# A change to a kernel

A Trainium2 kernel in raw Bass. Each change is traced through the code before it is run; then its result is given, and at the end why.

## The inputs

From the reference program:

~~~python
kernel_name = 'mk_flamingo_gated_d1_seqx_r4_893e5c'
~~~

The reference program's inputs, by name, type and shape:

~~~text
x: float32 [4, 512, 512]
itok_BxS_13_99985: int32 [4, 512]
ctx_2048: float32 [4, 512, 512]
g_xattn: float32 [1]
g_ffn: float32 [1]
L0_ffn_gate_W: float32 [6, 512]
L0_ffn_W1: float32 [6, 512, 352]
L0_ffn_b1: float32 [6, 352]
L0_ffn_W2: float32 [6, 352, 512]
L0_ffn_b2: float32 [6, 512]
~~~

## The kernel

This version passes the check below. Parts that the changes do not touch are left out, as marked.

~~~python
from contextlib import ExitStack
import math
import concourse.bass as bass
from concourse import mybir
FP32 = mybir.dt.float32
FP32R = mybir.dt.float32r
BF16 = mybir.dt.bfloat16
FP16 = mybir.dt.float16
I32 = mybir.dt.int32
U32 = mybir.dt.uint32
U16 = mybir.dt.uint16
ALU = mybir.AluOpType
ACT = mybir.ActivationFunctionType
AX_X = mybir.AxisListType.X
P = 128
EPS = 1e-5
VOCAB = 25000
def at_least(engine, sem, value):
    if not (isinstance(value, int) and value <= 0):
        engine.wait_ge(sem, value)
def wait_apart(engine, sem, value, counted):
    engine.wait_ge(sem, value)
    if not isinstance(value, int):
        engine.sem_inc(counted, 1)
class Chain:
    def __init__(self, engine, sem, counted):
        self.engine, self.sem, self.counted, self.at = engine, sem, counted, 0
    def sign(self, ins):
        self.at = self.at + 1
        ins.then_inc(self.sem, 1)
        return self.at
    def wait(self, count, apart=False):
        if apart:
            wait_apart(self.engine, self.sem, count, self.counted)
        else:
            self.engine.wait_ge(self.sem, count)
    def run(self, ins, apart=False):
        self.wait(self.sign(ins), apart)
def flamingo_kernel(nc, x, ids, ctx, g_xattn, g_ffn, gate_w, w1, b1, w2, b2, out):
    B, S, D = x.shape
    E = ctx.shape[0]
    F1 = ctx.shape[1]
    NE, _, F2 = w1.shape
    N = B * S
    KD = D // P
    DS = D + 2
    KF1 = F1 // P
    IDC = N // P
    FIRST_BY_POOL = 3
    FAR = 1024.0
    AFTER_ROWS = E - 1
    WARM = (30, 10, 9)
    TILES = N // P + E - 1
    RING = 8
    AHEAD = 4
    TT = S // P
    EARLY = TT + E - 1
    PREP = TILES - 7
    PAIRED = range(E + 1, TILES)
    LATER = TILES - E
    TURNED = E + 3
    BY_ACT = (0, 1)
    BY_DVE = tuple(n for n in range(E * KD) if n not in BY_ACT)
    FC = -(-F2 // P)
    MA = F2 - (FC - 1) * P
    MB = P - MA
    LW = F2 - MB - (FC - 1) * P
    TABLES = KD + 2 * FC + 1
    ORDER = (tuple(range(FC)), (0, FC - 1, 1))
    REST = (FC - 1) * P
    W1N = KD * P + KD * REST
    WN = W1N + FC * D
    PARTS = [slice(0, KD * P), slice(KD * P, W1N), slice(W1N, WN)]
    EXPERT_IDS = VOCAB // E
# ... lines 75 to 77 left out
    x1_rows = nc.dram_tensor("x1_scratch", [N + TILES * P, DS], FP32, kind="Internal").ap()
    with ExitStack() as stack:
        def sb(name, shape, dt=FP32):
            return stack.enter_context(nc.sbuf_tensor(name, shape, dt))
        def sem(name):
            return stack.enter_context(nc.semaphore(name))
        banks = [stack.enter_context(nc.psum_tensor(f"bank{i}", [P, 512], FP32)) for i in range(8)]
        hT_ps, aT_ps, y_ps, z_ps = banks[0:4]
        t_ps, hid_ps, o_ps = banks[0:2], (z_ps, y_ps), banks[4:8]
# ... lines 87 to 100 left out
        act_last = sb("act_last", [P, S])
        X1B = TT * DS
        CTX = E * KD * F1 * 4
        FIRST = [TT * D * 4, 2 * S * 4, KD * S * 4, KD * S * 4, X1B * 4]
        region = (nc.sbuf_base + 31) // 32 * 32
        sb("region", [P, (2 * CTX + sum(FIRST)) // 4])
        def at(name, shape, dt, offset):
            return nc.alloc_sbuf_tensor_at(name, shape, dt, offset=region + offset)
# ... lines 109 to 124 left out
        def turned(j):
            return TURNED <= j < TILES
        def hT_of(j):
            return (hT1_hi, hT1_lo) if j == 1 or (turned(j) and j % 2) else (hT_hi, hT_lo)
        def hT_bank(j):
            return aT_ps if j == 1 else hT_ps
        def z_bank(j):
            return y_ps if j == 0 else z_ps
# ... lines 133 to 137 left out
        def x1_of(b, start, size):
            return (x1_even, x1_odd, x1_third)[b % 3][:, start:start + size]
        def by_dma(b):
            return 1 < b < B
        def mix_bank(b):
            return t_ps[1] if b else o_ps[0]
        def rest_of(tensor, start, stop):
            return tensor[:, PARTS[1]].rearrange("p (k f) -> p k f", k=KD)[:, :, start:stop]
        def part_of(tensor, piece, s=0):
            if piece == 1:
                return rest_of(tensor, 0, P + LW if s else REST)
            if piece == 0:
                return tensor[:, PARTS[0]].rearrange("p (k f) -> p k f", k=KD)
            return tensor[:, PARTS[2]]
        def h2T_of(b, k):
            place = slice((b % 2) * (KD * S) + k * S, (b % 2) * (KD * S) + (k + 1) * S)
            if b == 0:
                place = slice(k * S, (k + 1) * S)
                return h2T_hi0[:, place], h2T_lo0[:, place]
            return ctx_hi[:, place], ctx_lo[:, place]
# ... lines 158 to 169 left out
        def ring_place(r, start, size):
            return x_eighth[:, start:start + size] if r == RING - 1 else x_ring[:, r * DS + start:r * DS + start + size]
        used = [IDC * 2 * TILES // 2]
        def table(*shape):
            start = used[0]
            used[0] = start + math.prod(shape)
            assert used[0] <= WN - D
            flat = w_raw[0][:, start:used[0]]
            if len(shape) == 1:
                return flat
            return flat.rearrange("p (a b) -> p a b", b=shape[1])
# ... lines 181 to 214 left out
        DIGITS = 2
        tile_hot = w_raw[0][:, 0:IDC * DIGITS * LATER // 2].bitcast(FP16).rearrange("p (c g j) -> p c g j", g=DIGITS, j=LATER)
        slot_hot = w_raw[1][:, 0:IDC * P // 2].bitcast(FP16).rearrange("p (c s) -> p c s", s=P)
        FIRST_AT = IDC * P // 2
# ... lines 219 to 289 left out
        hid_done, gelu_done, a2_ready = sem("hid_done"), sem("gelu_done"), sem("a2_ready")
        pair_done, o_done, o_taken, out_stored = sem("pair_done"), sem("o_done"), sem("o_taken"), sem("out_stored")
        pads_made, waited = sem("pads_made"), sem("waited")
        b1_padded, masks_made = sem("b1_padded"), sem("masks_made")
        half_copied, folded = sem("half_copied"), sem("folded")
# ... lines 295 to 303 left out
        def b1_of(s, c, rows, e):
            place = (KD + s * FC + c) * NE
            return tables[rows, place:place + NE][:, bass.ds(e, 1)]
        def halves_of(b, t):
            if b == B - 1 and t == TT - 1:
                return [slice(0, D // 2), slice(D // 2, D)]
            return [slice(0, D)]
        def store_rows(engine, b, t, cols, taken):
            engine.wait_ge(o_taken, taken + 1)
            engine.dma_start(out.rearrange("b s d -> (b s) d")[b * S + t * P:b * S + (t + 1) * P, cols],
                             x1_of(b, t * DS + cols.start, cols.stop - cols.start)).then_inc(out_stored, 16)
        primed = (o_taken, out_stored, gelu_done, a2_ready)
        def wait_primed(engine, sem, value):
            engine.wait_ge(sem, value + 1)
        def wait_pair(engine, b, s):
            if s == 0:
                engine.wait_ge(pair_done, b + 1)
            else:
                engine.wait_ge(o_done, TT * (b + 1))
        @block.sync
        def _(sp):
# ... lines 325 to 331 left out
            def load_x1(b):
                for t in range(TT):
                    sp.dma_start(x1_of(b, t * DS, DS),
                                 x1_rows[bass.ds(b * S + t * P, P), :]).then_inc(x1_here[t], 16)
            def load_experts(b):
# ... lines 337 to 341 left out
                def w1_cols(e, start, stop):
                    return w1[bass.ds(e, 1), :, start:stop].rearrange("o (k p) f -> p (o k) f", p=P)
                def w2_rows(e, start, stop):
                    return w2[bass.ds(e, 1), start:stop].rearrange("o f d -> (o f) d")
                def w2_blocks(e, start):
                    return w2[bass.ds(e, 1), start:start + full].rearrange("o (c p) d -> p (o c) d", p=P)
# ... lines 348 to 359 left out
                sp.dma_start(part_of(second, 0), w1_cols(two, MB, MB + P)).then_inc(w1_here[1], 16)
                sp.dma_start(rest_of(second, 0, P + LW), w1_cols(two, MB + P, F2)).then_inc(w1_rest_here[1], 16)
                for e, rows in ((one, (64, 65, 96)), (two, (66, 67, 97))):
                    for row in rows:
                        sp.dma_start(b2_rows[row:row + 1, :], b2[bass.ds(e, 1), :]).then_inc(w2_here[1], 16)
                sp.dma_start(blocks[1], w2_blocks(two, MB)).then_inc(w2_here[1], 16)
                for half in range(2):
                    sp.dma_start(second[half * LW:(half + 1) * LW, last], w2_rows(two, F2 - LW, F2)).then_inc(w2_here[1], 16)
            def store(b):
                for t in range(TT):
                    store_rows(sp, b, t, halves_of(b, t)[0], TT * b + t + 1)
            def turn_row_words(js):
                for j in js:
                    sp.wait_ge(row_words_made, j - TURNED + 1)
                    sp.dma_start_transpose(row_words_T[:, j % 2], row_words[:, j % 2].rearrange("p g d -> p (g d)")).then_inc(
                        row_words_turned[j % 2], 16)
# ... lines 376 to 383 left out
            def turn_words(b):
                for t in range(TT):
                    sp.wait_ge(words_made, TT * (b - 2) + t + 1)
                    if t == 0:
                        at_least(sp, first_joined, 2 * (b - 2))
                    sp.dma_start_transpose(words_T[:, t], words[:, t].rearrange("p g d -> p (g d)")).then_inc(words_turned[t], 16)
# ... lines 390 to 407 left out
        def _(pool):
# ... lines 409 to 434 left out
            pool.wait_ge(masks_made, 6)
            pool.tensor_tensor(bias_mask[:, 0:2], bias_mask[:, 0:2], bias_mix[:, 0:2], ALU.add).then_inc(masks_made, 1)
            pool.wait_ge(pslot_done, 1)
            for c in range(FIRST_BY_POOL):
# ... lines 439 to 444 left out
            def gather(j, r):
                pool.indirect_dma_start(ring_place(r, 0, D), None, x_rows,
                                        bass.IndirectOffsetOnAxis(get_rows[:, j:j + 1], 0)).then_inc(gathered[r], 16)
            def inverse_root(j):
                pool.wait_ge(ve_ready, j + 1)
                pool.tensor_tensor(rstd1[:, :], ve1[:, :], half[:, 0:1],
                                   ALU.pow).then_inc(rstd_ready, 1)
            def scatter(j, r):
                pool.wait_ge(x1_ready, j + 1)
                deviation = ring_place(r, DS - 1, 1)
                chain.run(pool.tensor_tensor(deviation, deviation, half[:, 0:1], ALU.pow), apart=True)
                pool.indirect_dma_start(x1_rows, bass.IndirectOffsetOnAxis(put_rows[:, j:j + 1], 0),
                                        ring_place(r, 0, DS), None).then_inc(scattered[r], 16)
            def landed(j):
                pool.wait_ge(scattered[j % RING], 16 * (j // RING) + 16)
                pool.sem_inc(tiles_landed, 1)
# ... lines 461 to 466 left out
            def by_expert(values):
                return values.unsqueeze(2).to_broadcast([P, E, IDC])
# ... lines 469 to 481 left out
            run(pool.tensor_tensor(ahead[:, :], jump[:, 0, :], jump[:, 1, :], ALU.add))
            pool.tensor_tensor(ptile[:, :], own_tile[:, :], ahead[:, :], ALU.add).then_inc(ptile_made, 1)
            inverse_root(E - 1)
            pool.wait_ge(routed, 2)
# ... lines 486 to 493 left out
            def exponents(b):
                pool.wait_ge(neg_max_ready, b + 1)
                pool.tensor_tensor(expo[:, :], euler[:, :], logit[:, :], ALU.pow).then_inc(expo_done, 1)
# ... lines 497 to 513 left out
            def round_w2(b):
                pool.wait_ge(w2_here[1], 16 * W2_DMAS[1] * (b + 1))
                wait_pair(pool, b - 1, 1)
                pool.tensor_copy(part_of(w_hi[1], 2, 1), part_of(w_raw[1], 2, 1)).then_inc(w2_rounded, 1)
            def join_first(b):
                pool.wait_ge(hid_done, 2 * FC * (b - 1))
                pool.wait_ge(words_turned[0], 16 * (b - 1))
                wait_primed(pool, a2_ready, 2 * FC * (b - 1) + 2)
                to = joined[b % 2][:, :].bitcast(U16).rearrange("p (k s g) -> p g k s", k=KD, g=2)
                for g in range(2):
                    pool.tensor_copy(to[:, g, :, 0:P], words_T[:, 0, g * KD:(g + 1) * KD]).then_inc(first_joined, 1)
# ... lines 525 to 530 left out
        def _(dve):
# ... lines 532 to 551 left out
            with nc.allow_low_precision(reason="counts up to the number of columns are exact in bfloat16"):
                dve.tensor_reduce(rowcnt[:, :], member[:, :, :], AX_X, ALU.add).then_inc(rowcnt_done, 1)
            flat = member[:, :, :].rearrange("p e c -> p (e c)")
            run(dve.tensor_tensor_scan(scan0[:, 1:1 + E * IDC], ones[:, 0:E * IDC], flat, 0.0, ALU.mult, ALU.add))
# ... lines 556 to 558 left out
            SHIFT = P.bit_length() - 1
            def by_expert(values):
                return values.unsqueeze(2).to_broadcast([P, E, IDC])
# ... lines 562 to 588 left out
            run(dve.tensor_tensor(ntile[:, E:2 * E], ntile[:, E:2 * E], ntile[:, 0:E], ALU.subtract))
            dve.tensor_tensor_scan(ends[:, :], ones[:, 0:2 * E], ntile[:, :], float(E), ALU.mult, ALU.add).then_inc(ext_made, 1)
            def rows_of(place, bank, size, signal):
                run(dve.scalar_tensor_tensor(unused[:, place], bank[:, size:2 * size], 1.0, slot[:, place], ALU.subtract, ALU.mult))
                run(dve.tensor_tensor(rows_f[:, place], bank[:, 0:size], unused[:, place], ALU.subtract))
                dve.tensor_scalar(get_rows[:, place], rows_f[:, place], float(N - 1), None, ALU.min).then_inc(signal, 1)
                dve.tensor_copy(put_rows[:, place], rows_f[:, place]).then_inc(signal, 1)
# ... lines 596 to 602 left out
            def ring_row(j, start, size):
                return ring_place(j % RING, start, size)
            def rows_statistics(j):
                dve.wait_ge(gathered[j % RING], 16 * (j // RING) + 16)
                run(dve.bn_stats(stats1[:, :], ring_row(j, 0, D)), apart=True)
                run(dve.bn_aggr(mv1[:, :], stats1[:, :]))
                dve.tensor_scalar(ve1[:, :], mv1[:, 1:2], EPS, None, ALU.add).then_inc(ve_ready, 1)
            def add(j, bank):
                dve.wait_ge(y_done, j + 1)
                place = ring_row(j, 0, D)
                dve.scalar_tensor_tensor(place, bank[:, :], tg[:, 0:1], place, ALU.mult, ALU.add).then_inc(y_taken, 1)
            def statistics(j):
                wait_apart(dve, y_taken, j + 1, waited)
                run(dve.bn_stats(stats2[:, :], ring_row(j, 0, D)), apart=True)
                run(dve.bn_aggr(mv2[:, :], stats2[:, :]))
                dve.tensor_tensor(ring_row(j, D, 2), mv2[:, :], eps_row[:, :], ALU.add).then_inc(x1_ready, 1)
            def residual(j, bank=y_ps):
                add(j, bank)
                statistics(j)
            def normalise(j):
                dve.wait_ge(rstd_ready, j + 1)
                at_least(dve, hT_done, min(j, TURNED))
                at_least(dve, row_words_made, j - TURNED)
                dve.tensor_scalar(h[:, :], ring_row(j, 0, D), mv1[:, 0:1], rstd1[:, :],
                                  ALU.subtract, ALU.mult).then_inc(h_ready, 1)
            def h_low(j):
                dve.wait_ge(hT_hi_done, j + 1)
                hi, lo = hT_of(j)
                source = hT_joined[j % 2] if turned(j) else hT_bank(j)
                dve.tensor_tensor(lo[:, :, :].rearrange("p k t -> p (k t)"), source[:, :],
                                  hi[:, :, :].rearrange("p k t -> p (k t)").bitcast(FP32),
                                  ALU.subtract).then_inc(hT_lo_done, 1)
            def a_low(j, bank=aT_ps, hi=aT_hi, lo=aT_lo):
                dve.wait_ge(aT_hi_done, j + 1)
                dve.tensor_tensor(lo[:, :, :].rearrange("p k t -> p (k t)"), bank[:, :],
                                  hi[:, :, :].rearrange("p k t -> p (k t)").bitcast(FP32),
                                  ALU.subtract).then_inc(aT_lo_done, 1)
            def up(j):
                dve.wait_ge(silu_done, j + 1)
                dve.tensor_tensor(a[:, :], z_bank(j)[:, :], a[:, :], ALU.mult).then_inc(a_ready, 1)
            def ctx_low(n):
                dve.wait_ge(ctx_hi_done, n + 1)
                dve.tensor_tensor(ctx_lo[:, n * F1:(n + 1) * F1], o_ps[n % 4][:, :],
                                  ctx_hi[:, n * F1:(n + 1) * F1].bitcast(FP32), ALU.subtract).then_inc(ctx_lo_done, 1)
# ... lines 647 to 682 left out
            chain.wait(ended_by)
            dve.scalar_tensor_tensor(te_i[:, :], ended[:, :, E - 1], -float(E), te[:, :], ALU.mult, ALU.add).then_inc(te_made, 1)
            residual(0)
            ctx_low(14)
# ... lines 687 to 689 left out
            def row_step(j, between=None):
                add(j - 2, y_ps)
                a_low(j - 1)
                if between:
# ... lines 694 to 702 left out
            for j in range(2, PREP):
# ... lines 704 to 707 left out
                if j == TURNED - 2:
                    add(j - 2, y_ps)
                    normalise(TURNED)
                    rows_statistics(j + 3)
# ... lines 712 to 716 left out
                if j in PAIRED or j + 1 in PAIRED:
                    if j not in PAIRED:
                        normalise(j + 1)
                    add(j - 2, y_ps)
                    rows_statistics(j + 2)
                    statistics(j - 2)
# ... lines 723 to 734 left out
            def ffn_normalise(b, ts=range(TT)):
                at_least(dve, h2T_done, KD * min(b, 2))
                at_least(dve, words_made, TT * (b - 2))
                for t in ts:
                    dve.wait_ge(x1_here[t], 16 * b + 16)
                    dve.tensor_scalar(h2[:, t * D:(t + 1) * D], x1_of(b, t * DS, D), x1_of(b, t * DS + D, 1),
                                      x1_of(b, t * DS + D + 1, 1), ALU.subtract, ALU.mult).then_inc(h2_ready, 1)
            def ffn_h_low(b, banks, ks=range(KD)):
                for k in ks:
                    dve.wait_ge(h2T_hi_done, KD * b + k + 1)
                    hi, lo = h2T_of(b, k)
                    turned = joined[b % 2][:, k * S:(k + 1) * S] if by_dma(b) else banks[k % len(banks)][:, :]
                    dve.tensor_tensor(lo, turned, hi.bitcast(FP32), ALU.subtract).then_inc(h2T_lo_done, 1)
            def scale_logits(b):
                dve.wait_ge(logit_done, b + 1)
                run(dve.tensor_scalar(logit[:, :], t_ps[0][0:1, 0:NE], 1.0 / S, None, ALU.mult))
                run(dve.tensor_reduce(neg_max[:, :], logit[:, :], AX_X, ALU.max, negate=True))
                dve.tensor_scalar(logit[:, :], logit[:, :], neg_max[:, 0:1], None, ALU.add).then_inc(neg_max_ready, 1)
            def choose(b):
                dve.wait_ge(expo_done, b + 1)
                run(dve.tensor_reduce(esum[:, :], expo[:, :], AX_X, ALU.add))
                run(dve.reciprocal(einv[:, :], esum[:, :]))
                run(dve.tensor_scalar(prob[:, 0:NE], expo[:, :], einv[:, 0:1], None, ALU.mult), apart=True)
                run(dve.max(top[:, :], prob[:, :]), apart=True)
                dve.max_index(top_idx[:, :], top[:, :], prob[:, :]).then_inc(gate_ready, 1)
            def mixing(b):
                run(dve.tensor_tensor(tsum[:, :], top[:, 0:1], top[:, 1:2], ALU.add))
                run(dve.reciprocal(tinv[:, :], tsum[:, :]))
                run(dve.tensor_scalar(mix1[:, 0:2], top[:, 0:2], tinv[:, 0:1], tg[0:1, 1:2], ALU.mult, ALU.mult))
                run(dve.tensor_copy(mix1[:, 2:4].bitcast(FP32R), mix1[:, 0:2]))
                dve.tensor_tensor(mix1[:, 4:6], mix1[:, 0:2], mix1[:, 2:4], ALU.subtract).then_inc(mix1_ready, 1)
            def spread_mix(b):
                dve.wait_ge(mix_spread, b + 1)
                spread, at = mix_bank(b), (b % 2) * 3
                dve.tensor_copy(mix[:, at:at + 2], spread[:, 0:2])
                dve.tensor_copy(mix[0:MA, at + 2:at + 3], spread[0:MA, 0:1])
                dve.tensor_copy(mix[MA:P, at + 2:at + 3], spread[MA:P, 1:2])
                run(dve.tensor_tensor(bias_mix[LW:P, :], spread[LW:P, 2:6], bias_mask[LW:P, :], ALU.mult))
                dve.tensor_reduce(bias_of[LW:P, b % 2:b % 2 + 1], bias_mix[LW:P, :], AX_X, ALU.add).then_inc(mix_ready, 1)
            def split_low(b, s, piece):
                dve.wait_ge(hi_done[s], len(PARTS) * b + piece + 1)
                if s == 1 and piece == 2 and by_dma(b + 1):
                    dve.wait_ge(w2_rounded, b)
                raw, hi, lo = w_raw[s], w_hi[s], w_lo[s]
                if s == 0 or piece == 0:
                    dve.tensor_tensor(part_of(lo, piece), part_of(raw, piece), part_of(hi, piece).bitcast(FP32),
                                      ALU.subtract).then_inc(lo_done[s], 1)
                elif piece == 1:
                    dve.tensor_tensor(rest_of(hi, P + LW, REST), rest_of(raw, P, P + LW), rest_of(hi, P, P + LW).bitcast(FP32),
                                      ALU.subtract)
                    dve.tensor_tensor(rest_of(lo, 0, P), rest_of(raw, 0, P), rest_of(hi, 0, P).bitcast(FP32),
                                      ALU.subtract).then_inc(lo_done[s], 1)
                else:
                    dve.tensor_tensor(lo[:, W1N:WN - D], raw[:, W1N:WN - D], hi[:, W1N:WN - D].bitcast(FP32),
                                      ALU.subtract).then_inc(lo_done[s], 1)
            def split_low_last(b):
                dve.wait_ge(hi_done[1], len(PARTS) * (b + 1))
                if by_dma(b + 1):
                    dve.wait_ge(w2_rounded, b)
                raw, hi, lo = w_raw[1], w_hi[1], w_lo[1]
                last = slice(WN - D, WN)
                dve.tensor_tensor(lo[MA:P, last], b2_rows[MA:P, :], lo[MA:P, last].bitcast(FP32), ALU.subtract)
                dve.tensor_tensor(lo[0:LW, last], raw[0:LW, last], hi[0:LW, last].bitcast(FP32), ALU.subtract)
            def fold(b):
                dve.wait_ge(half_copied, b + 1)
                bank = hid_ps[(FC + ORDER[1].index(FC - 1)) % 2]
                dve.tensor_tensor(act[0:LW, 0, :], bank[0:LW, :], act[0:LW, 0, :], ALU.add).then_inc(folded, 1)
            def fill_bias(b):
                dve.tensor_scalar(a2_lo[LW:P, FC - 1, :].rearrange("p (t s) -> p t s", s=P),
                                  ones[LW:P, :].unsqueeze(1).to_broadcast([P - LW, TT, P]),
                                  bias_of[LW:P, b % 2:b % 2 + 1], None, ALU.mult)
            def weigh_last(b):
                dve.wait_ge(gelu_done, (2 * b + 1) * FC + ORDER[1].index(FC - 1) + 2)
                w = mix[0:LW, (b % 2) * 3 + 1:(b % 2) * 3 + 2]
                src = act_last[0:LW, :]
                c = FC - 1
                run(dve.tensor_scalar(a2_hi[0:LW, c, :], src, w, None, ALU.mult))
                dve.tensor_scalar(a2_lo[0:LW, c, :], src, w, None, ALU.mult)
                dve.scalar_tensor_tensor(a2_hi[LW:P, c, :], src, w, a2_hi[0:LW, c, :].bitcast(FP32),
                                         ALU.mult, ALU.subtract).then_inc(a2_ready, 1)
            def weigh(b, s, c):
                dve.wait_ge(gelu_done, (2 * b + s) * FC + ORDER[s].index(c) + 2)
                if 2 * b + s > 0:
                    wait_pair(dve, *divmod(2 * b + s - 1, 2))
                if s == 0 and c == 0:
                    dve.wait_ge(mix_ready, b + 1)
                src = act[:, c % 2, :] if c < FC - 1 else act_last[:, :]
                column = (b % 2) * 3 + (s if c < FC - 1 else 2)
                w = mix[:, column:column + 1]
                run(dve.tensor_scalar(a2_hi[:, c, :], src, w, None, ALU.mult))
                dve.scalar_tensor_tensor(a2_lo[:, c, :], src, w, a2_hi[:, c, :].bitcast(FP32),
                                         ALU.mult, ALU.subtract).then_inc(a2_ready, 1)
            def finish(b):
                for t in range(TT):
                    dve.wait_ge(o_done, TT * b + t + 1)
                    for cols in halves_of(b, t):
                        place = x1_of(b, t * DS + cols.start, cols.stop - cols.start)
                        dve.tensor_tensor(place, o_ps[t][:, cols], place, ALU.add).then_inc(o_taken, 1)
            for j in range(PREP, TILES):
                row_step(j, (lambda: scale_logits(0)) if j == PREP + 4 else None)
# ... lines 835 to 849 left out
            residual(TILES - 2)
            residual(TILES - 1, aT_ps)
            split_low(0, 0, 2)
            def batch(b, more):
                joined_ahead = by_dma(b + 1)
                weigh(b, 0, 0)
                weigh(b, 0, 1)
                split_low(b, 1, 0)
                split_low(b, 1, 1)
                if joined_ahead:
                    split_low_last(b)
                weigh(b, 0, 2)
                if joined_ahead:
                    split_low(b, 1, 2)
                else:
                    if more:
                        ffn_normalise(b + 1)
                    split_low_last(b)
                if more:
                    ffn_h_low(b + 1, t_ps)
                    scale_logits(b + 1)
                if not joined_ahead:
                    split_low(b, 1, 2)
                if more:
                    choose(b + 1)
                    mixing(b + 1)
                weigh(b, 1, 0)
                fill_bias(b)
                fold(b)
                if by_dma(b + 2):
                    ffn_normalise(b + 2, range(0, TT // 2))
                weigh_last(b)
                weigh(b, 1, 1)
                if by_dma(b + 2):
                    ffn_normalise(b + 2, range(TT // 2, TT))
                if more:
                    spread_mix(b + 1)
                    for piece in range(len(PARTS)):
                        split_low(b + 1, 0, piece)
                finish(b)
            for b in range(0, B - 1):
                batch(b, True)
            batch(B - 1, False)
        @block.scalar
        def _(sc):
            sc.dma_start(gates_in[:, 0:1], g_xattn.rearrange("(o n) -> o n", o=1)).then_inc(gates_here, 16)
            sc.dma_start(gates_in[:, 1:2], g_ffn.rearrange("(o n) -> o n", o=1)).then_inc(gates_here, 16)
            sc.dma_start(gw_rows[:, :], gate_w).then_inc(gw_here, 16)
            sc.dma_start(b1_rows[:, MA:MA + F2], b1).then_inc(gw_here, 16)
            def h_high(j):
                sc.wait_ge(hT_done, j + 1)
                at_least(sc, z_done, j if j > 1 else 0)
                sc.activation(hT_of(j)[0][:, :, :].rearrange("p k t -> p (k t)"), hT_bank(j)[:, :], ACT.Copy).then_inc(hT_hi_done, 1)
            def a_high(j):
                sc.wait_ge(aT_done, j + 1)
                at_least(sc, y_done, j)
                sc.activation(aT_hi[:, :, :].rearrange("p k t -> p (k t)"), aT_ps[:, :], ACT.Copy).then_inc(aT_hi_done, 1)
            def silu_of(j):
                sc.wait_ge(z_done, j + 1)
                sc.activation(a[:, :], z_bank(j)[:, :], ACT.Silu).then_inc(silu_done, 1)
            warming = Chain(sc, warmed, waited)
            def bring_tables(function):
                warming.run(sc.activation(warm[:, :], tg[0:1, :], function))
            def ctx_high(n):
                sc.wait_ge(ctxT_done, n + 1)
                sc.activation(ctx_hi[:, n * F1:(n + 1) * F1], o_ps[n % 4][:, :], ACT.Copy).then_inc(ctx_hi_done, 1)
            def ctx_low_alone(n):
                sc.wait_ge(ctx_rest_done, BY_ACT.index(n) + 1)
                sc.activation(ctx_lo[:, n * F1:(n + 1) * F1], o_ps[n % 4][:, :], ACT.Copy).then_inc(ctx_lo_by_act, 1)
            sc.wait_ge(tanh_in, 1)
            sc.activation(tg[:, :], z_ps[:, 0:2], ACT.Tanh).then_inc(tg_done, 1)
# ... lines 921 to 930 left out
            sc.wait_ge(gwT_done, 1)
            sc.activation(tables[:, :], y_ps[:, 0:TABLES * NE], ACT.Copy).then_inc(gwT_copied, 1)
            for n in range(8, 11):
                ctx_high(n)
# ... lines 935 to 943 left out
            def part_row(j):
                sc.wait_ge(h_ready, j + 1)
                at_least(sc, row_words_turned[j % 2], 16 * ((j - TURNED) // 2))
                sc.activation(row_words[:, j % 2], h[:, :].bitcast(U16).rearrange("p (d g) -> p g d", g=2),
                              ACT.Copy).then_inc(row_words_made, 1)
            def join_row(j):
                sc.wait_ge(row_words_turned[j % 2], 16 * ((j - TURNED) // 2 + 1))
                sc.wait_ge(z_done, j - 1)
                to = hT_joined[j % 2][:, :].bitcast(U16).rearrange("p (k s g) -> p g k s", k=KD, g=2)
                sc.activation(to, row_words_T[:, j % 2].rearrange("p (g k) s -> p g k s", g=2), ACT.Copy).then_inc(row_words_joined, 1)
                sc.wait_ge(row_words_joined, j - TURNED + 1)
                sc.activation(hT_of(j)[0][:, :, :].rearrange("p k t -> p (k t)"), hT_joined[j % 2][:, :], ACT.Copy).then_inc(hT_hi_done, 1)
            def tile_step(j, between=None):
                a_high(j - 1)
# ... lines 958 to 964 left out
                if j + 1 < TURNED:
                    h_high(j + 1)
                if j >= TURNED - 2 and turned(j + 3):
                    part_row(j + 3)
            for j in range(2, PREP):
                tile_step(j)
            def ffn_h_high(b, banks, ks=range(KD)):
                for k in ks:
                    if by_dma(b):
                        turned = joined[b % 2][:, k * S:(k + 1) * S]
                    else:
                        sc.wait_ge(h2T_done, KD * b + k + 1)
                        turned = banks[k % len(banks)][:, :]
                    sc.activation(h2T_of(b, k)[0], turned,
                                  ACT.Identity, accum_out=hsum[:, k:k + 1]).then_inc(h2T_hi_done, 1)
            def part_words(b, ts):
                for t in ts:
                    sc.wait_ge(h2_ready, TT * b + t + 1)
                    if b > 2:
                        sc.wait_ge(words_turned[t], 16 * (b - 2))
                    sc.activation(words[:, t], h2[:, t * D:(t + 1) * D].bitcast(U16).rearrange("p (d g) -> p g d", g=2),
                                  ACT.Copy).then_inc(words_made, 1)
            def join_words(b, ts):
                for t in ts:
                    sc.wait_ge(words_turned[t], 16 * (b - 1))
                    to = joined[b % 2][:, :].bitcast(U16).rearrange("p (k s g) -> p g k s", k=KD, g=2)
                    sc.activation(to[:, :, :, t * P:(t + 1) * P], words_T[:, t].rearrange("p (g k) s -> p g k s", g=2),
                                  ACT.Copy).then_inc(words_joined, 1)
            def split_high(b, s, piece):
                here, each = ((w1_here[s], 16), (w1_rest_here[s], 16 * W1_REST_DMAS[s]), (w2_here[s], 16 * W2_DMAS[s]))[piece]
                sc.wait_ge(here, each * (b + 1))
                if b > 0:
                    wait_pair(sc, b - 1, s)
                if s == 1 and piece == 2:
                    copied = sc.activation(w_lo[1][LW:P, WN - D:WN], b2_rows[LW:P, :], ACT.Copy)
                    if by_dma(b + 1):
                        copied.then_inc(hi_done[1], 1)
                        return
                sc.activation(part_of(w_hi[s], piece, s), part_of(w_raw[s], piece, s), ACT.Copy).then_inc(hi_done[s], 1)
            def gelu_of(b, s, c, chosen):
                k = s * FC + ORDER[s].index(c)
                wait_primed(sc, a2_ready, 2 * FC * b + max(k - FC + 1, 0))
                if c < FC - 1:
                    sc.wait_ge(hid_done, 2 * FC * b + k + 1)
                    sc.activation(act[:, c % 2, :], hid_ps[k % 2][:, :], ACT.Gelu,
                                  bias=b1_of(s, c, slice(0, P), chosen[s])).then_inc(gelu_done, 1)
                elif s == 0:
                    sc.wait_ge(hid_done, 2 * FC * b + k + 1)
                    sc.activation(act_last[0:MA, :], hid_ps[k % 2][0:MA, :], ACT.Gelu, bias=b1_of(0, c, slice(0, MA), chosen[0]))
                    sc.activation(act_last[MA:P, :], hid_ps[k % 2][MA:P, :], ACT.Gelu,
                                  bias=b1_of(1, FC, slice(MA, P), chosen[1])).then_inc(gelu_done, 1)
                else:
                    sc.wait_ge(hid_done, 2 * FC * b + k + 1)
                    wait_primed(sc, a2_ready, (2 * b + 1) * FC + 1)
                    sc.activation(act[0:LW, 0, :], hid_ps[k % 2][LW:P, :], ACT.Copy).then_inc(half_copied, 1)
                    sc.wait_ge(folded, b + 1)
                    sc.activation(act_last[0:LW, :], act[0:LW, 0, :], ACT.Gelu,
                                  bias=b1_of(1, c, slice(0, LW), chosen[1])).then_inc(gelu_done, 1)
            for j in range(PREP, TILES):
                if j == PREP + 3:
                    tile_step(j, lambda: ffn_h_high(0, o_ps, [2]))
                    ffn_h_high(0, o_ps, [3])
                else:
                    tile_step(j)
                if j == PREP + 2:
                    ffn_h_high(0, o_ps, [0, 1])
            split_high(0, 0, 0)
            split_high(0, 0, 1)
            sc.wait_ge(aT_done, TILES)
            sc.activation(hT_hi[:, :, :].rearrange("p k t -> p (k t)"), hT_ps[:, :], ACT.Copy).then_inc(aT_hi_done, 1)
            split_high(0, 0, 2)
            sc.wait_ge(tiles_landed, 2 * RING)
            sc.wait_ge(gwT_copied, 1)
            def batch(b, more):
                bring_tables(ACT.Gelu)
                wait_apart(sc, gate_ready, b + 1, waited)
                chosen = [sc.value_load(top_idx[0:1, s:s + 1], min_val=0, max_val=NE - 1) for s in range(2)]
                joined_ahead = by_dma(b + 1)
                gelu_of(b, 0, 0, chosen)
                split_high(b, 1, 0)
                split_high(b, 1, 1)
                gelu_of(b, 0, 1, chosen)
                split_high(b, 1, 2)
                if joined_ahead:
# ... lines 1049 to 1071 left out
        def _(pe):
            def warm_up(count, bank=o_ps[3]):
                for _ in range(count):
                    pe.transpose(bank[:, 0:P], ident[:, :], ident[:, :])
            pe.wait_ge(ones_made, 1)
            for _ in range(WARM[0]):
# ... lines 1078 to 1084 left out
            def spread_gates():
                pe.wait_ge(gates_here, 32)
                pe.matmul(z_ps[:, 0:2], ones[0:1, :], gates_in[0:1, :], start=True, stop=True).then_inc(tanh_in, 1)
            def turn_small_tables():
                pe.wait_ge(gw_here, 32)
                for k in range(KD):
                    pe.transpose(y_ps[:, k * NE:(k + 1) * NE], gw_rows[:, k * P:(k + 1) * P], ident[0:NE, 0:NE])
                pe.wait_ge(b1_padded, 2)
                starts = [MA, MA + P, MA + 2 * P, MA + MB, MA + MB + P, MA + MB + 2 * P, 0]
                for c, start in enumerate(starts):
                    last = pe.transpose(y_ps[:, (KD + c) * NE:(KD + c + 1) * NE], b1_rows[:, start:start + P], ident[0:NE, 0:NE])
                last.then_inc(gwT_done, 1)
            def invert(bank, slots, tiles, size):
                for c in range(IDC):
                    last = pe.matmul(bank[:, 0:DIGITS * size], slots[:, c, :],
                                     tiles[:, c].rearrange("p g j -> p (g j)"), start=(c == 0), stop=(c == IDC - 1))
                return last
            def split_product(dst, stationary, moving, first, last):
                s_hi, s_lo = stationary
                m_hi, m_lo = moving
                pe.matmul(dst, s_hi, m_lo, start=first, stop=False)
                pe.matmul(dst, s_hi, m_hi, start=False, stop=False)
                return pe.matmul(dst, s_lo, m_hi, start=False, stop=last)
            def transpose_h(j):
                pe.wait_ge(h_ready, j + 1)
                at_least(pe, hT_lo_done, j if j > 1 else 0)
                for k in range(KD):
                    last = pe.transpose(hT_bank(j)[:, k * P:(k + 1) * P], h[:, k * P:(k + 1) * P], ident[:, :])
                last.then_inc(hT_done, 1)
            def transpose_a(j, bank=aT_ps):
                pe.wait_ge(a_ready, j + 1)
                if j == 0:
                    pe.wait_ge(hT_lo_done, 2)
                at_least(pe, aT_lo_done, j)
                for k in range(KF1):
                    last = pe.transpose(bank[:, k * P:(k + 1) * P], a[:, k * P:(k + 1) * P], ident[:, :])
                last.then_inc(aT_done, 1)
            def expert_of(j):
                return j if j < E else pe.value_load(te_i[0:1, bass.ds(j - E, 1)], min_val=0, max_val=E - 1)
            def expert_product(e, dst, src_hi, src_lo, lo_done, count, first_wait=None, middle=None, between=None):
                def product(k, src, weights, first, last):
                    return pe.matmul(dst[:, :], src[:, k, :], weights[:, bass.ds(e * (KD * F1) + k * F1, F1)],
                                     start=first, stop=last)
# ... lines 1128 to 1136 left out
                for k in range(KD):
                    if between and k == KD - 1:
                        between()
                    last = product(k, src_lo, ctx_hi, False, k == KD - 1)
                return last
            def by_act_until(n):
                return sum(m < n for m in BY_ACT)
            def by_dve_until(n):
                return sum(m < n for m in BY_DVE)
            def first_product(j, e, middle=None):
                def low_context():
                    pe.wait_ge(ctx_lo_by_act, by_act_until((j + 1) * KD))
                    pe.wait_ge(ctx_lo_done, by_dve_until((j + 1) * KD))
                pe.wait_ge(hT_hi_done, j + 1)
                at_least(pe, a_ready, j if j > 1 else 0)
                if j < E:
                    pe.wait_ge(ctx_hi_done, (j + 1) * KD)
                hi, lo = hT_of(j)
                expert_product(e, z_bank(j), hi, lo, hT_lo_done, j + 1, low_context if j < E else None,
                               middle).then_inc(z_done, 1)
            def second_product(j, e, between=None):
                pe.wait_ge(aT_hi_done, j + 1)
                at_least(pe, y_taken, j)
                expert_product(e, y_ps, aT_hi, aT_lo, aT_lo_done, j + 1, between=between).then_inc(y_done, 1)
            def transpose_ctx(n):
                e, k = divmod(n, KD)
                if k == 0:
                    pe.wait_ge(ctx_here[e], 16)
                if n >= 4 and n - 4 in BY_ACT:
                    pe.wait_ge(ctx_lo_by_act, by_act_until(n - 3))
                elif n >= 4:
                    pe.wait_ge(ctx_lo_done, by_dve_until(n - 3))
                for m in range(KF1):
                    last = pe.transpose(o_ps[n % 4][:, m * P:(m + 1) * P], raw_ctx[:, e, m, k * P:(k + 1) * P], ident[:, :])
                last.then_inc(ctxT_done, 1)
            def rest_of_ctx(n):
                pe.wait_ge(neg_ident_made, 1)
                pe.wait_ge(ctx_hi_done, n + 1)
                e, k = divmod(n, KD)
                for m in range(KF1):
                    pe.matmul(o_ps[n % 4][:, m * P:(m + 1) * P], raw_ctx[:, e, m, k * P:(k + 1) * P],
                              ident[:, :], is_transpose=True, start=(m == 0), stop=False)
                pe.matmul(o_ps[n % 4][:, :], neg_ident[:, :], ctx_hi[:, n * F1:(n + 1) * F1],
                          start=False, stop=True).then_inc(ctx_rest_done, 1)
# ... lines 1181 to 1213 left out
            def tile_step(j):
                if j == E:
                    pe.wait_ge(te_made, 1)
                e_before, e = expert_of(j - 1), expert_of(j)
                transpose_a(j - 1)
                if j in PAIRED and not turned(j + 1):
                    transpose_h(j + 1)
                first_product(j, e)
                if j not in PAIRED:
                    transpose_h(j + 1)
                second_product(j - 1, e_before)
            for j in range(2, PREP):
                tile_step(j)
            def transpose_h2(b, ks):
                pe.wait_ge(h2_ready, TT * b + TT)
                for k in ks:
                    if k == 1:
                        pe.wait_ge(mix_ready, b)
                    pe.wait_ge(h2T_lo_done, KD * b + max(k - 1, 0))
                    for t in range(TT):
                        last = pe.transpose(t_ps[k % 2][:, t * P:(t + 1) * P],
                                            h2[:, t * D + k * P:t * D + (k + 1) * P], ident[:, :])
                    last.then_inc(h2T_done, 1)
            def transpose_first_h2():
                pe.wait_ge(h2_ready, TT)
                for k in range(KD):
                    for t in range(TT):
                        last = pe.transpose(o_ps[k][:, t * P:(t + 1) * P],
                                            h2[:, t * D + k * P:t * D + (k + 1) * P], ident[:, :])
                    last.then_inc(h2T_done, 1)
            def logits(b):
                if isinstance(b, int) and b == 0:
                    pe.wait_ge(h2T_hi_done, KD)
                    pe.wait_ge(hT_lo_done, TURNED)
                else:
                    pe.wait_ge(h2T_hi_done, KD * b + KD)
                    if by_dma(b):
                        pe.wait_ge(neg_max_ready, b)
                    else:
                        pe.wait_ge(h2T_lo_done, KD * b + KD - 1)
                for k in range(KD):
                    last = pe.matmul(t_ps[0][0:1, 0:NE], hsum[:, k:k + 1], gwT[:, k, :], start=(k == 0), stop=(k == KD - 1))
                last.then_inc(logit_done, 1)
            def spread_mix(b):
                pe.wait_ge(mix1_ready, b + 1)
                if by_dma(b):
                    pe.wait_ge(mix_ready, b)
                pe.matmul(mix_bank(b)[:, 0:6], ones[0:1, :], mix1[:, :], start=True, stop=True).then_inc(mix_spread, 1)
            def hidden_block(b, s, c, k):
# ... lines 1263 to 1266 left out
                col0 = k * P if c == 0 else KD * P + k * REST + (c - 1) * P
                bank = hid_ps[(s * FC + ORDER[s].index(c)) % 2]
                if s == 1 and c == FC - 1:
                    h_hi, h_lo = h2T_of(b, k)
                    both, high = w_hi[1][:, col0:col0 + P], w_hi[1][:, col0:col0 + LW]
                    if k < KD - 1:
                        pe.matmul(bank[:, :], both, h_hi, start=(k == 0), stop=False)
                    last = pe.matmul(bank[0:LW, :], high, h_lo, start=False, stop=False)
                    if k == KD - 1:
                        last = pe.matmul(bank[:, :], both, h_hi, start=False, stop=True)
                    return last
                return split_product(bank[:, :], (w_hi[s][:, col0:col0 + P], w_lo[s][:, col0:col0 + P]),
                                     h2T_of(b, k), k == 0, k == KD - 1)
            def hidden(b, s, more=False):
                for n, c in enumerate(ORDER[s]):
                    k6 = s * FC + n
                    wait_primed(pe, gelu_done, 2 * FC * b + max(k6 - 1, 0))
                    for k in range(1 if b == 0 and k6 == 0 else 0, KD):
                        last = hidden_block(b, s, c, k)
                        if more and b == 0 and n == 0 and k == 1:
                            logits(b + 1)
                    last.then_inc(hid_done, 1)
                    if more and n == FC - 1:
                        spread_mix(b + 1)
            def output(b, s, cs, ts=range(TT)):
                pe.wait_ge(lo_done[s], len(PARTS) * (b + 1))
                for c in cs:
                    pe.wait_ge(a2_ready, (2 * b + s) * FC + ORDER[s].index(c) + 2)
                if s == 0 and cs[0] == 0:
                    wait_primed(pe, o_taken, TT * b)
                for t in ts:
                    for c in cs:
                        place = slice(W1N + c * D, W1N + (c + 1) * D)
                        a2 = (a2_hi[:, c, t * P:(t + 1) * P], a2_lo[:, c, t * P:(t + 1) * P])
                        if s == 1 and c == FC - 1:
                            pe.matmul(o_ps[t][:, :], a2[0], w_hi[1][:, place], start=False, stop=False)
                            last = pe.matmul(o_ps[t][:, :], a2[1], w_lo[1][:, place], start=False, stop=False)
                        else:
                            last = split_product(o_ps[t][:, :], a2, (w_hi[s][:, place], w_lo[s][:, place]),
                                                 s == 0 and c == 0, s == 1 and c == ORDER[1][-1])
                    if s == 1 and cs[-1] == ORDER[1][-1]:
                        last.then_inc(o_done, 1)
                return last
            e_before, e = expert_of(PREP - 1), expert_of(PREP)
            for j in range(PREP, TILES):
                if j == PREP + 4:
                    logits(0)
                transpose_a(j - 1)
                first_product(j, e)
                if j == TILES - 1:
                    pe.wait_ge(h2T_lo_done, 1)
                    spread_mix(0)
                if j + 1 < TILES:
                    if j == PREP + 2:
                        transpose_first_h2()
                    second_product(j - 1, e_before)
                    e_before, e = e, expert_of(j + 1)
                else:
                    second_product(j - 1, e_before, lambda: transpose_a(TILES - 1, hT_ps))
            pe.wait_ge(a_ready, TILES)
            hidden_block(0, 0, 0, 0)
            pe.wait_ge(aT_hi_done, TILES)
            expert_product(e, aT_ps, hT_hi, hT_lo, aT_lo_done, TILES).then_inc(y_done, 1)
            pe.wait_ge(y_taken, TILES - 1)
            full = list(range(FC - 1))
            def batch(b, more):
                hidden(b, 0)
                output(b, 0, full)
                output(b, 0, [FC - 1], range(0, TT // 2))
                if more and not by_dma(b + 1):
                    transpose_h2(b + 1, (0, 1))
                output(b, 0, [FC - 1], range(TT // 2, TT)).then_inc(pair_done, 1)
                if more and b > 0:
                    logits(b + 1)
                elif more:
                    transpose_h2(b + 1, (2, 3))
                hidden(b, 1, more)
                for c in ORDER[1]:
                    output(b, 1, [c])
            for b in range(0, B - 1):
                batch(b, True)
            batch(B - 1, False)
_INS = ["x", "itok_BxS_13_99985", "ctx_2048", "g_xattn", "g_ffn", "L0_ffn_gate_W", "L0_ffn_W1", "L0_ffn_b1",
        "L0_ffn_W2", "L0_ffn_b2"]
def kernel(**inputs):
    import numpy as _np
    import concourse.bacc as _bacc
    from concourse import mybir as _mybir
    from concourse.bass_utils import run_bass_kernel_spmd as _run
    nc = _bacc.Bacc("TRN2", target_bir_lowering=False, num_devices=1)
    arrays, args = {}, []
    for name in _INS:
        a = _np.ascontiguousarray(inputs[name])
        arrays[f"in_{name}"] = a
        args.append(nc.dram_tensor(f"in_{name}", a.shape, _mybir.dt.from_np(a.dtype), kind="ExternalInput").ap())
    shape = inputs["x"].shape
    args.append(nc.dram_tensor("out_0", shape, _mybir.dt.float32, kind="ExternalOutput").ap())
    flamingo_kernel(nc, *args)
    r = _run(nc, [arrays], core_ids=[0])
    return r.results[0]["out_0"]
~~~

## The check

Each version is built for the chip and then run in the instruction-level simulator with its race detector on. The run must end, and the outputs must be finite and agree with the reference within bounds. A version can fail by a data race, a semaphore race, a deadlock, NaN or inf, wrong values, a read of memory that it has not written, or a refusal by the build. The simulator fills memory that was never written with NaN and refuses most reads of bytes that still belong to an earlier tile.

## Change 1, to the kernel above

~~~diff
--- before.py
+++ after.py
@@ -798,7 +798,7 @@
             def fold(b):
                 dve.wait_ge(half_copied, b + 1)
                 bank = hid_ps[(FC + ORDER[1].index(FC - 1)) % 2]
-                dve.tensor_tensor(act[0:LW, 0, :], bank[0:LW, :], act[0:LW, 0, :], ALU.add).then_inc(folded, 1)
+                dve.tensor_tensor(act[0:LW, 1, :], bank[0:LW, :], act[0:LW, 1, :], ALU.add).then_inc(folded, 1)
             def fill_bias(b):
                 dve.tensor_scalar(a2_lo[LW:P, FC - 1, :].rearrange("p (t s) -> p t s", s=P),
                                   ones[LW:P, :].unsqueeze(1).to_broadcast([P - LW, TT, P]),
@@ -874,11 +874,11 @@
                     choose(b + 1)
                     mixing(b + 1)
                 weigh(b, 1, 0)
+                fold(b)
                 fill_bias(b)
-                fold(b)
+                weigh_last(b)
                 if by_dma(b + 2):
                     ffn_normalise(b + 2, range(0, TT // 2))
-                weigh_last(b)
                 weigh(b, 1, 1)
                 if by_dma(b + 2):
                     ffn_normalise(b + 2, range(TT // 2, TT))
@@ -1004,6 +1004,8 @@
             def gelu_of(b, s, c, chosen):
                 k = s * FC + ORDER[s].index(c)
                 wait_primed(sc, a2_ready, 2 * FC * b + max(k - FC + 1, 0))
+                if s == 1 and c == 1:
+                    wait_primed(sc, gelu_done, 2 * FC * b + k)
                 if c < FC - 1:
                     sc.wait_ge(hid_done, 2 * FC * b + k + 1)
                     sc.activation(act[:, c % 2, :], hid_ps[k % 2][:, :], ACT.Gelu,
@@ -1015,10 +1017,9 @@
                                   bias=b1_of(1, FC, slice(MA, P), chosen[1])).then_inc(gelu_done, 1)
                 else:
                     sc.wait_ge(hid_done, 2 * FC * b + k + 1)
-                    wait_primed(sc, a2_ready, (2 * b + 1) * FC + 1)
-                    sc.activation(act[0:LW, 0, :], hid_ps[k % 2][LW:P, :], ACT.Copy).then_inc(half_copied, 1)
+                    sc.activation(act[0:LW, 1, :], hid_ps[k % 2][LW:P, :], ACT.Copy).then_inc(half_copied, 1)
                     sc.wait_ge(folded, b + 1)
-                    sc.activation(act_last[0:LW, :], act[0:LW, 0, :], ACT.Gelu,
+                    sc.activation(act_last[0:LW, :], act[0:LW, 1, :], ACT.Gelu,
                                   bias=b1_of(1, c, slice(0, LW), chosen[1])).then_inc(gelu_done, 1)
             for j in range(PREP, TILES):
                 if j == PREP + 3:
@@ -1333,9 +1334,9 @@
                 hidden(b, 0)
                 output(b, 0, full)
                 output(b, 0, [FC - 1], range(0, TT // 2))
+                output(b, 0, [FC - 1], range(TT // 2, TT)).then_inc(pair_done, 1)
                 if more and not by_dma(b + 1):
                     transpose_h2(b + 1, (0, 1))
-                output(b, 0, [FC - 1], range(TT // 2, TT)).then_inc(pair_done, 1)
                 if more and b > 0:
                     logits(b + 1)
                 elif more:
~~~

### Trace

1. Hunks in order.
 - `fold`: in-place operand `act[0:LW, 0, :]` becomes `act[0:LW, 1, :]`.
 - DVE `batch`: `fold` goes before `fill_bias`, and `weigh_last` before the first half of `ffn_normalise(b + 2)`.
 - `gelu_of`: new wait on `gelu_done` for s=1, c=1.
 - `gelu_of` else branch: the wait on `a2_ready` of `(2 * b + 1) * FC + 1` goes; copy and Gelu use `act` slot 1.
 - PE `batch`: the second half of `output(b, 0, [FC - 1])` with `pair_done` moves ahead of `transpose_h2(b + 1, (0, 1))`.

2. Numbers. `starts` has 2·FC+1 = 7 entries, so FC=3 and `ORDER` is ((0,1,2),(0,2,1)). The rows 64 to 67, 96 and 97 suggest LW=64 and MA=96. Gelu index k runs (0,0)=0, (0,1)=1, (0,2)=2, (1,0)=3, (1,2)=4, (1,1)=5. Primed semaphores carry +1, so after gelu k `gelu_done` is 6b+k+2.

3. Can the half copy overwrite `act` slot 1 while `weigh(b,0,1)` reads it? At k=4 the first wait is `a2_ready` ≥ 6b+max(4-3+1,0)+1 = 6b+3, which is the primer plus weighs (0,0) and (0,1). For b=0 that is 3, for b=1 it is 9, and the same offset holds in the last batch. The slot is free.

4. The removed wait was for 6b+5, which also covered `weigh(b,0,2)` reading `act_last`. The Gelu writes `act_last[0:LW]`; what orders it now? `sc.wait_ge(folded, b + 1)` stands before it. `fold` follows `weigh(b,1,0)` on DVE, and that calls `wait_pair` for `pair_done` ≥ b+1. PE signals it only after `output(b,0,[2])` waited `a2_ready` ≥ 6b+2+2 = 6b+4, which is `weigh(b,0,2)` complete. The chain is made of semaphores, not queue order. The partitions MA:P are not written by this Gelu.

5. Can gelu (1,1) overwrite slot 1 too soon? It writes `act[:, 1, :]`, last read by `fold` and by the ACT Gelu at k=4. ACT has passed `folded` ≥ b+1, which closes `fold`. The new wait is 6b+5+1 = 6b+6, exactly the value after gelu k=4: 6 for b=0, 12 for b=1. Apart from the primer, every increment needed precedes it on ACT, so it cannot block, and no later increment can substitute since (1,1) itself is next. The call order of k=4 and 5 is in left-out lines, but `weigh_last` waits 6b+6 and `weigh(b,1,1)` 6b+7, which presuppose it.

6. Next batch: slot 0 at k=0 waits `a2_ready` ≥ 6b+7, all six weighs. Slot 0 is now untouched by the copy, so `weigh(b,1,0)` reading it needs no guard from the copy.

7. PSUM: the copy reads `hid_ps[0][LW:P]`, then `fold` reads `[0:LW]` after `half_copied`. PE writes bank 0 again at k6=0 of the next batch behind `gelu_done` ≥ 6b+7; meanwhile (1,1) goes to bank 1 after 6b+5, when gelu (1,0) is done. `fold` has one PSUM and one SBUF input, both at partition 0. Legal.

8. Moving `fill_bias` later: it writes `a2_lo[LW:P, 2]`, read earlier by `output(b,0,[2])`; `weigh(b,1,0)` waited `pair_done`. PE's next read waits for the `weigh_last` increment, which still comes after `fill_bias` on the strict-FIFO DVE and behind a chained wait.

9. Does `weigh_last` before `ffn_normalise(b+2)` close a cycle? It waits 6b+6 from the k=4 Gelu. Part of ACT's `batch` is left out. Could `part_words(b+2)` stand before that Gelu? Its `h2_ready` comes after `fold`, and `fold` needs `half_copied` from the same `gelu_of` call; the earlier order would already have locked. So it stands after, and the Gelu needs only `folded`. No cycle.

10. PE swap: only b=0 has `more and not by_dma(b + 1)`. The moved output uses `o_ps`; its `a2_ready` and `lo_done` waits were already met. The transposes use `t_ps`. Does anyone use `pair_done` to mean the transposes are done? `h2` reuse waits `h2T_done` ≥ 8, `ffn_h_high` waits `h2T_done`, and `split_high` guards weights only. DVE supplies `h2_ready` and `mix_ready` without `pair_done` before `weigh(0,1,0)`. Some sync lines are unseen.

11. The riskiest access is the `act_last[0:LW]` write with its `a2_ready` wait gone; `sc.wait_ge(folded, b + 1)` closes it through `pair_done`. Slot 1 reuse is closed by the new `gelu_done` wait. The forecast is a pass.

Verdict before the run: it passes the check (chance of passing: 88 in 100).

### Result

The version passed the check.

## Why change 1 passed

A near version failed with a data race:

~~~text
RaceCondition: Single-core race (core 0)
WRITE(act_53) without proper synchronization with prior op READ(act_53) which is Activation instruction #129, but this WRITE is only synchronized with Activation instructions through #128.
Prior Instruction I-2204 : ACT Activation out=[dt.float32@act_last_set:[[512, 64], [1, 512]]] in=[dt.float32@act_53_set+512:[[1024, 64], [1, 512]], dt.float32@tables_set:R[Activation_tmp_2202][[66, 64], [1, 1]], 1, 0] func=ActivationFunctionType.Gelu  update:S[gelu_done]++1
[cut]
~~~

From that version to this one:

~~~diff
--- before.py
+++ after.py
@@ -1005,4 +1005,6 @@
                 k = s * FC + ORDER[s].index(c)
                 wait_primed(sc, a2_ready, 2 * FC * b + max(k - FC + 1, 0))
+                if s == 1 and c == 1:
+                    wait_primed(sc, gelu_done, 2 * FC * b + k)
                 if c < FC - 1:
                     sc.wait_ge(hid_done, 2 * FC * b + k + 1)
~~~

The weakest place is the second use of `act` slot 1. After the change the order-4 block (s=1, c=2) copies half a bank into `act[0:LW, 1, :]`, `fold` adds in place, and ACT's Gelu reads that slot into `act_last[0:LW, :]`. The order-5 block (s=1, c=1) then writes `act[:, 1, :]` on the same engine. In the old code the half sat in slot 0, so the two Gelus touched different slots.

Without the new lines, gelu (1,1) waits `a2_ready` for 6b+4 and `hid_done` for 6b+6. Neither counts the completion of the ACT Gelu that reads the slot. `folded` orders `fold`, but comes before that Gelu. The near version's message names this read: `I-2204` reads `act_53_set+512` on 64 partitions with stride 1024, which is slot 1, and writes `act_last`; the later write of `act_53` is ordered only through #128, not #129.

`wait_primed(sc, gelu_done, 2 * FC * b + k)` with k=5 waits for 6b+6, the value that Gelu's own increment brings. The rule comes from the message: the checker wants a wait or an explicit drain even between two conflicting compute instructions of ACT.

On a chip. No chip run of this version is shown, and a pass in the simulator leaves that open.

The trace in hindsight. The forecast was right. Step 5 decided it: it computed 6b+6 for the new wait and matched it to the Gelu of k=4, the read that the near version's message names. Its `folded` clause closes only `fold`; the Gelu's own read is closed by the new wait alone. Steps 3 and 4 closed the removed `a2_ready` wait with counts that recompute: 6b+3 for the slot, 6b+4 through `pair_done` for `act_last`. Steps 5, 9 and 10 lean on left-out lines of ACT's `batch` and of sync, and step 2 infers LW=64, which the message's 64 partitions support. The result settles, for the simulator, the doubts about unseen order in steps 9 and 10.

To carry over. When a change moves a scratch value into another buffer slot, check the next writer of that slot against its last reader, even on the same engine, and find a wait or an explicit drain that proves that read complete.
